# A change to a kernel

A Trainium2 kernel in raw Bass. Each change is traced through the code before it is run; then its result is given, and at the end why.

## The kernel

This version passes the check below.

~~~python
import concourse.bass as bass
from concourse import mybir
from contextlib import ExitStack
class Linear:
    def __init__(self, register, times, plus):
        self.register, self.times, self.plus = register, times, plus
    def __add__(self, k):
        return Linear(self.register, self.times, self.plus + k)
    def __sub__(self, k):
        return self + -k
    def __mul__(self, k):
        return Linear(self.register, self.times * k, self.plus * k)
    __radd__, __rmul__ = __add__, __mul__
def value(x):
    return x if isinstance(x, int) else x.register * x.times + x.plus
def build_cin_tower(nc, dense_ctx, ids, tables, W_top1, b_top1, W_top2, b_top2, W_top3, f0, f1, f2, out):
    fp32 = mybir.dt.float32
    fp32r = mybir.dt.float32r
    ALU = mybir.AluOpType
    ACT = mybir.ActivationFunctionType
    AX = mybir.AxisListType
    AP = bass.AP
    B, F = ids.shape
    D = tables[0].shape[1]
    M = f0.shape[1]
    P = 128
    CHUNKS = B // P
    GRP = 4
    DB = D // GRP
    N = P // GRP * D
    GROUPS = CHUNKS * GRP
    KK = 3
    SHIFTS = (F + 1) // 2
    T1 = -(-SHIFTS // KK)
    R1 = F * KK
    PARTS = ((0, 1), (1, 4), (4, T1))
    BF = 4
    BLOCKS = -(-F // BF)
    BY_ACT = (0, 3, 5, 8)
    BY_DVE = tuple(b for b in range(BLOCKS) if b not in BY_ACT)
    YBANKS = 5
    J = P // D
    U = P // J
    UG = U // GRP
    FB = F + 1
    H1, H2 = W_top1.shape[1], W_top2.shape[1]
    M1, M2 = H1 // P, H2 // P
    DC = dense_ctx.shape[1]
    LASTC = CHUNKS - 1
    GB = UG * BLOCKS
    ACTS = len(BY_ACT)
    SUMS = F - BF * ACTS
    JOINS = 5
    L1_PROD, L1_HIGH, L1_LOW, L1_MULTIPLY = ([4 * t + at for t in range(T1)] for at in (0, 2, 3, 8))
    X1_HIGH, X1_LOW = 33, 34
    LAG, TR_LAG = 1, 1
    CONTRACT_AT = ((2, 8, 14, 20), (56, 62, 68, 74), (82, 88, 94, 100), (122, 128, 134, 140))
    X0R_SECOND_AT, X0T_AT, X0R_FIRST_AT = 11, (86, 92, 98, 104), 150
    L3_FIELDS = 4
    L3_AT = tuple(26 + 2 * i for i in range(-(-F // L3_FIELDS)))
    TOP1_AT, TOP2_AT, TOP3_AT = (50, 51, 53, 54), (61, 63), 70
    DIAG_AT = ((22, 25, 28, 31), (75, 76, 77, 79), (101, 102, 104, 105), (142, 144, 147, 149))
    STORE_AT = (106, 107, 109, 111)
    GATHERS_FROM = 10
    PER_UNIT = 3
    x0_twice = nc.dram_tensor("x0_twice", [CHUNKS, GRP, 2 * F, N], fp32).ap()
    f0_fg = nc.dram_tensor("f0_fg", [F, 2 * F, M], fp32).ap()
    f0_gf = nc.dram_tensor("f0_gf", [F, 2 * F, M], fp32).ap()
    with ExitStack() as ctx:
        def sb(name, shape, dt=fp32):
            return ctx.enter_context(nc.sbuf_tensor(name, shape, dt))
        def ps(name, shape):
            return ctx.enter_context(nc.psum_tensor(name, shape, fp32))
        def sem(name):
            return ctx.enter_context(nc.semaphore(name))
        w1_high = sb("w1_high", [R1, T1, M], fp32r)
        w1_low = sb("w1_low", [R1, T1, M], fp32r)
        w2_high = sb("w2_high", [P, F, M], fp32r)
        w2_low = sb("w2_low", [P, F, M], fp32r)
        w3 = sb("w3", [P, F, M])
        wt1 = sb("wt1", [P, 3, H1])
        wt1_dense = sb("wt1_dense", [DC, H1])
        wt2 = sb("wt2", [P, M1, H2])
        wt3 = sb("wt3", [P, M2])
        bt1 = sb("bt1", [P, M1])
        bt2 = sb("bt2", [P, M2])
        ident = sb("ident", [P, P])
        own_sample = sb("own_sample", [P, J])
        own_shift = sb("own_shift", [R1, KK])
        keep = sb("keep", [R1, KK])
        ids_sb = sb("ids_sb", [P, F], mybir.dt.int32)
        emb = sb("emb", [P, F, D])
        dense_T = sb("dense_T", [DC, B])
        x0T = sb("x0T", [F, D * P])
        pair_a = sb("pair_a", [R1, N])
        pair_b = sb("pair_b", [R1, T1, N])
        prod = sb("prod", [R1, 2, N])
        prod_high = sb("prod_high", [R1, 2, N], fp32r)
        prod_low = sb("prod_low", [R1, 2, N], fp32r)
        x1_high = sb("x1_high", [P, 2, N], fp32r)
        x1_low = sb("x1_low", [P, 2, N], fp32r)
        scaled_y = sb("scaled_y", [P, 2, ACTS, BF, P])
        sum_y = sb("sum_y", [P, 2, BF, P])
        r1_part = sb("r1_part", [P, U, J])
        r1 = sb("r1", [P, P])
        x2T = sb("x2T", [P, 2, UG, P])
        x0R = sb("x0R", [P, U, FB])
        x0_diag = sb("x0_diag", [P, UG, J, FB])
        cross = sb("cross", [P, P, FB])
        r3 = sb("r3", [P, P])
        h1 = sb("h1", [P, M1, P])
        h2 = sb("h2", [P, M2, P])
        y_sb = sb("y_sb", [1, P])
        scaled_flat = scaled_y[:].rearrange("p a b c n -> p (a b c n)")
        f0_sb = scaled_flat[0:R1, 0:T1 * M].rearrange("p (c m) -> p c m", m=M)
        f0T_sb = scaled_flat[0:R1, T1 * M:2 * T1 * M].rearrange("p (c m) -> p c m", m=M)
        f1_sb = cross[:].rearrange("p b f -> p (b f)")[:, 0:F * M].rearrange("p (f m) -> p f m", m=M)
        dense_sb = x2T[:, 0, 0, :].rearrange("p (c k) -> p c k", k=DC)
        p_x1 = ps("p_x1", [P, N])
        p_y = [ps(f"p_y_{i}", [P, BF * P]) for i in range(YBANKS)]
        p_cross = ps("p_cross", [P, N])
        p_top = ps("p_top", [P, N])
        filter1_copied = sem("filter1_copied")
        filter1_in = sem("filter1_in")
        filter2_in = sem("filter2_in")
        filter3_in = sem("filter3_in")
        top_in = sem("top_in")
        dense_in = sem("dense_in")
        ids_in = sem("ids_in")
        gathered = sem("gathered")
        ident_ready = sem("ident_ready")
        setup_done = sem("setup_done")
        ones_set = sem("ones_set")
        x0_stored = [sem(f"x0_stored_{g}") for g in range(GRP)]
        pair_a_in = sem("pair_a_in")
        pair_b_in = [sem(f"pair_b_in_{i}") for i in range(len(PARTS))]
        weights_high = sem("weights_high")
        weights_split = sem("weights_split")
        prod_ready = sem("prod_ready")
        high_ready = sem("high_ready")
        low_ready = sem("low_ready")
        prod_used = sem("prod_used")
        x1_high_ready = sem("x1_high_ready")
        x1_low_ready = sem("x1_low_ready")
        y_ready = sem("y_ready")
        scaled = sem("scaled")
        summed = sem("summed")
        joined = sem("joined")
        parts_ready = sem("parts_ready")
        r1_ready = sem("r1_ready")
        tr_ready = sem("tr_ready")
        tr_evac = sem("tr_evac")
        diag_ready = sem("diag_ready")
        cross_summed = sem("cross_summed")
        cross_ready = sem("cross_ready")
        top_summed = sem("top_summed")
        top_evac = sem("top_evac")
        out_stored = sem("out_stored")
        def is_last(c, g):
            return isinstance(c, int) and c == LASTC and g == GRP - 1
        def group(c, g):
            return GRP * c + g
        def unit(c, g, u):
            return U * c + UG * g + u
        def after(c, g):
            return (c, g + 1) if g + 1 < GRP else (c + 1, 0)
        def before(c, g):
            return (c, g - 1) if g else (c - 1, GRP - 1)
        def place(x, ring):
            if isinstance(x, int):
                return x % ring
            assert x.times % ring == 0
            return x.plus % ring
        def x0T_bank(c, k):
            return p_y[k] if isinstance(c, int) and c == 0 else p_top
        def tr_x0T(c, k):
            return 6 * c + k
        def tr_x0R(c, k):
            return 6 * c + GRP + k
        def top_use(c, k):
            return 2 + 4 * c + k
        def wait(eng, semaphore, count):
            if not (isinstance(count, int) and count <= 0):
                eng.wait_ge(semaphore, value(count))
        def worked_out(eng, count):
            return count if isinstance(count, int) else eng.snap(eng.to_reg(value(count)))
        def chunks(eng, body, end):
            body(0)
            with eng.Fori(0, LASTC - 2) as before_c:
                body(Linear(before_c, 1, 1))
            body(LASTC - 1)
            body(LASTC)
            if end:
                end()
        def has_second_next(c):
            return isinstance(c, Linear) or c + 2 < CHUNKS
        block = ctx.enter_context(nc.Block())
        @block.sync
        def _(sp):
            sp.dma_start(ids_sb[:], ids[0:P, :]).then_inc(ids_in, 16)
            sp.dma_start(f0_fg[:, 0:F, :], f0.rearrange("(f g) m -> f g m", g=F)).then_inc(filter1_copied, 16)
            sp.dma_start(f0_fg[:, F:2 * F, :], f0.rearrange("(f g) m -> f g m", g=F)).then_inc(filter1_copied, 16)
            sp.dma_start(f0_gf[:, 0:F, :], f0.rearrange("(f g) m -> g f m", g=F)).then_inc(filter1_copied, 16)
            sp.dma_start(f0_gf[:, F:2 * F, :], f0.rearrange("(f g) m -> g f m", g=F)).then_inc(filter1_copied, 16)
            sp.dma_start(dense_sb, dense_ctx.rearrange("(c p) k -> p c k", p=P)).then_inc(dense_in, 16)
            sp.dma_start(f1_sb, f1.rearrange("(f g) m -> g f m", g=P)).then_inc(filter2_in, 16)
            sp.wait_ge(filter1_copied, 64)
            for dst, src in ((f0_sb, f0_fg), (f0T_sb, f0_gf)):
                sp.dma_start(dst, AP(tensor=src.tensor, offset=0,
                                     ap=[[(2 * F + 1) * M, F], [T1 * M, KK], [1, T1 * M]])).then_inc(filter1_in, 16)
            sp.dma_start(w3[:], AP(tensor=f2.tensor, offset=0,
                                   ap=[[M, P], [M * M, F], [1, M]])).then_inc(filter3_in, 16)
            sp.dma_start(wt1[:], W_top1[0:3 * P, :].rearrange("(k p) n -> p k n", p=P)).then_inc(top_in, 16)
            sp.dma_start(wt1_dense[:], W_top1[3 * P:3 * P + DC, :]).then_inc(top_in, 16)
            sp.dma_start(wt2[:], W_top2.rearrange("(k p) n -> p k n", p=P)).then_inc(top_in, 16)
            sp.dma_start(wt3[:], W_top3.rearrange("(k p) n -> p (k n)", p=P),
                         allow_slow_non_contiguous=True).then_inc(top_in, 16)
            sp.dma_start(bt1[:], b_top1.rearrange("(k p) -> p k", p=P),
                         allow_slow_non_contiguous=True).then_inc(top_in, 16)
            sp.dma_start(bt2[:], b_top2.rearrange("(k p) -> p k", p=P),
                         allow_slow_non_contiguous=True).then_inc(top_in, 16)
            def load_ids(c):
                sp.wait_ge(gathered, value(16 * F * c))
                sp.dma_start(ids_sb[:], AP(tensor=ids.tensor, offset=value(P * F * c),
                                           ap=[[F, P], [1, F]])).then_inc(ids_in, 16)
            def first_group(c, g):
                return isinstance(c, int) and c == 0 and g == 0
            def load_pair_b(c, g, part):
                lo, hi = PARTS[part]
                base = value((c * GRP + g) * (2 * F * N) + lo * N)
                stored = worked_out(sp, 16 * (c + 1))
                used = 0 if first_group(c, g) else worked_out(sp, T1 * group(*before(c, g)) + hi)
                sp.wait_ge(x0_stored[g], stored)
                if not first_group(c, g):
                    sp.wait_ge(prod_ready, used)
                sp.dma_start(pair_b[:, lo:hi, :].rearrange("p c n -> p (c n)"),
                             AP(tensor=x0_twice.tensor, offset=base,
                                ap=[[N, F], [T1 * N, KK], [1, (hi - lo) * N]])).then_inc(pair_b_in[part], 16)
            def load_pair_a(c, g):
                base = value((c * GRP + g) * (2 * F * N))
                stored = worked_out(sp, 16 * (c + 1))
                used = 0 if first_group(c, g) else worked_out(sp, T1 * group(c, g))
                sp.wait_ge(x0_stored[g], stored)
                if not first_group(c, g):
                    sp.wait_ge(prod_ready, used)
                sp.dma_start(pair_a[:], AP(tensor=x0_twice.tensor, offset=base,
                                           ap=[[N, F], [0, KK], [1, N]])).then_inc(pair_a_in, 16)
            def load_pairs(c, g):
                for part in range(len(PARTS) - 1):
                    load_pair_b(c, g, part)
                load_pair_a(c, g)
                load_pair_b(c, g, len(PARTS) - 1)
            load_ids(1)
            load_pair_a(0, 0)
            for part in range(len(PARTS)):
                load_pair_b(0, 0, part)
            load_pairs(0, 1)
            def body(c):
                for g in range(GRP):
                    if g == GRP - 1 and has_second_next(c):
                        load_ids(c + 2)
                    two_on = after(*after(c, g))
                    if not (isinstance(two_on[0], int) and two_on[0] >= CHUNKS):
                        load_pairs(*two_on)
            chunks(sp, body, None)
            sp.wait_ge(out_stored, 16 * CHUNKS)
        @block.gpsimd
        def _(pool):
            pool.memset(ident[:], 0.0).then_inc(ident_ready, 1)
            pool.wait_ge(ident_ready, 1)
            pool.affine_select(out=ident[:], in_=ident[:], compare_op=ALU.not_equal, fill=1.0, base=0,
                               pattern=[[-1, P]], channel_multiplier=1).then_inc(ident_ready, 1)
            def gather_waits(c):
                pool.wait_ge(ids_in, value(16 * (c + 1)))
                if not (isinstance(c, int) and c == 0):
                    pool.wait_ge(tr_ready, value(tr_x0T(c - 1, GRP - 1) + 1))
            def gather(fields):
                for f in fields:
                    pool.indirect_dma_start(emb[:, f, :], None, tables[f],
                                            bass.IndirectOffsetOnAxis(ap=ids_sb[:, f:f + 1], axis=0)
                                            ).then_inc(gathered, 16)
            def join(c, g, u):
                n = unit(c, g, u)
                blocks = scaled_y[:, u % 2]
                pool.wait_ge(scaled, value(ACTS * n + 3))
                pool.tensor_tensor(blocks[:, 1], blocks[:, 1], blocks[:, 2], ALU.add).then_inc(joined, 1)
                pool.wait_ge(scaled, value(ACTS * n + 4))
                pool.wait_ge(joined, value(JOINS * n + 1))
                pool.tensor_tensor(blocks[:, 1], blocks[:, 1], blocks[:, 3], ALU.add).then_inc(joined, 1)
                pool.wait_ge(summed, value(SUMS * (n + 1)))
                pool.wait_ge(joined, value(JOINS * n + 2))
                pool.tensor_tensor(blocks[:, 1], blocks[:, 1], sum_y[:, u % 2], ALU.add).then_inc(joined, 1)
                pool.wait_ge(joined, value(JOINS * n + 3))
                pool.tensor_tensor(blocks[:, 1, 0:2], blocks[:, 1, 0:2], blocks[:, 1, 2:4], ALU.add).then_inc(joined, 1)
                if UG * g + u == GATHERS_FROM and has_second_next(c):
                    gather_waits(c + 2)
                pool.wait_ge(joined, value(JOINS * n + 4))
                wait(pool, cross_summed, UG * (group(c, g) - 1))
                pool.tensor_tensor(x2T[:, g % 2, u, :], blocks[:, 1, 0, :], blocks[:, 1, 1, :],
                                   ALU.add).then_inc(joined, 1)
            gather_waits(0)
            gather(range(F))
            gather_waits(1)
            gather(range(PER_UNIT * (U - GATHERS_FROM)))
            def body(c):
                for i in range(U):
                    join(c, i // UG, i % UG)
                    if i >= GATHERS_FROM:
                        done, there = PER_UNIT * (i - GATHERS_FROM), has_second_next(c)
                    else:
                        done = PER_UNIT * (U - GATHERS_FROM + i)
                        there = not isinstance(c, int) or c < LASTC
                    if there:
                        gather(range(min(done, F), min(done + PER_UNIT, F)))
            chunks(pool, body, None)
        @block.vector
        def _(dve):
            dve.memset(x0R[:, :, F:FB], 1.0).then_inc(ones_set, 1)
            dve.wait_ge(ident_ready, 2)
            dve.reduce_sum(own_sample[:], ident[:].rearrange("p (d j) -> p j d", j=J), AX.X).then_inc(setup_done, 1)
            dve.reduce_sum(own_shift[:], ident[0:R1, 0:R1].rearrange("p (f k) -> p k f", k=KK),
                           AX.X).then_inc(setup_done, 1)
            dve.wait_ge(setup_done, 2)
            dve.tensor_scalar(keep[:], own_shift[:], -1.0, 1.0, ALU.mult, ALU.add).then_inc(setup_done, 1)
            dve.wait_ge(filter1_in, 32)
            dve.wait_ge(setup_done, 3)
            dve.tensor_scalar(f0T_sb[:, 0, :], f0T_sb[:, 0, :], keep[:, 0:1], None, ALU.mult).then_inc(setup_done, 1)
            dve.wait_ge(setup_done, 4)
            dve.tensor_tensor(f0_sb, f0_sb, f0T_sb, ALU.add).then_inc(setup_done, 1)
            dve.wait_ge(setup_done, 5)
            dve.tensor_scalar(f0_sb[:, T1 - 1, :], f0_sb[:, T1 - 1, :], keep[:, KK - 1:KK], None,
                              ALU.mult).then_inc(setup_done, 1)
            dve.wait_ge(setup_done, 6)
            for n, (low, whole, high) in enumerate(((w1_low, f0_sb, w1_high), (w2_low, f1_sb, w2_high))):
                dve.wait_ge(weights_high, n + 1)
                dve.tensor_tensor(low[:], whole, high[:].bitcast(fp32), ALU.subtract).then_inc(weights_split, 1)
            def form(c, g, t):
                n = T1 * group(c, g) + t
                if t == 0:
                    dve.wait_ge(pair_a_in, value(16 * (group(c, g) + 1)))
                for part in range(len(PARTS)):
                    if t == PARTS[part][0]:
                        dve.wait_ge(pair_b_in[part], value(16 * (group(c, g) + 1)))
                wait(dve, low_ready, n - 1)
                dve.tensor_tensor(prod[:, place(n, 2), :], pair_b[:, t, :], pair_a[:], ALU.mult).then_inc(prod_ready, 1)
            def low(c, g, t):
                n = T1 * group(c, g) + t
                dve.wait_ge(high_ready, value(n + 1))
                wait(dve, prod_used, n - 1)
                dve.tensor_tensor(prod_low[:, place(n, 2), :], prod[:, place(n, 2), :],
                                  prod_high[:, place(n, 2), :].bitcast(fp32), ALU.subtract).then_inc(low_ready, 1)
            def x1_in(c, g):
                dve.wait_ge(x1_high_ready, value(group(c, g) + 1))
                dve.tensor_tensor(x1_low[:, g % 2, :], p_x1[:], x1_high[:, g % 2, :].bitcast(fp32),
                                  ALU.subtract).then_inc(x1_low_ready, 1)
                dve.reduce_sum(r1_part[:, UG * g:UG * (g + 1), :],
                               p_x1[:].rearrange("p (u d j) -> p u j d", d=D, j=J), AX.X).then_inc(parts_ready, 1)
            def r1_out(c):
                dve.wait_ge(parts_ready, value(GRP * (c + 1)))
                if not (isinstance(c, int) and c == 0):
                    dve.wait_ge(top_summed, value(top_use(c - 1, 1) + 1))
                dve.tensor_copy(r1[:], r1_part[:].rearrange("p u j -> p (u j)")).then_inc(r1_ready, 1)
                dve.wait_ge(r1_ready, value(c + 1))
            def sum_block(c, g, u, b):
                n = unit(c, g, u)
                k = BLOCKS * u + b
                first = b == BY_DVE[0]
                dve.wait_ge(y_ready, value(GB * group(c, g) + k + 1))
                if first:
                    dve.wait_ge(scaled, value(ACTS * n + 1))
                    wait(dve, joined, JOINS * (n - 1))
                    if g % 2 == 0 and u == 0:
                        dve.wait_ge(tr_evac, value(tr_x0R(c, g // 2) + 1))
                for f in range(BF * b, min(BF * (b + 1), F)):
                    i = f % BF
                    at = BF * BY_DVE.index(b) + i
                    if not first:
                        dve.wait_ge(summed, value(SUMS * n + at - BF + 1))
                    dve.scalar_tensor_tensor(sum_y[:, u % 2, i, :], p_y[k % YBANKS][:, i * P:(i + 1) * P],
                                             x0R[:, UG * g + u, f:f + 1],
                                             scaled_y[:, u % 2, 0, i, :] if first else sum_y[:, u % 2, i, :],
                                             ALU.mult, ALU.add).then_inc(summed, 1)
            for t in range(T1):
                form(0, 0, t)
                if t:
                    low(0, 0, t - 1)
            low(0, 0, T1 - 1)
            x1_in(0, 0)
            def body(c):
                for g in range(GRP):
                    for k in range(GB):
                        if k % BLOCKS in BY_DVE:
                            sum_block(c, g, k // BLOCKS, k % BLOCKS)
                        if g == GRP - 1 and k == X1_LOW - 1:
                            r1_out(c)
                        if not is_last(c, g):
                            if k in L1_PROD:
                                form(*after(c, g), L1_PROD.index(k))
                            if k in L1_LOW:
                                low(*after(c, g), L1_LOW.index(k))
                            if k == X1_LOW:
                                x1_in(*after(c, g))
            chunks(dve, body, None)
        @block.scalar
        def _(act):
            def evac(dst, idx, src):
                act.wait_ge(tr_ready, value(idx + 1))
                act.activation(dst, src, ACT.Copy).then_inc(tr_evac, 1)
            def x0T_batch(c, k):
                if k == 0 and not (isinstance(c, int) and c == 0):
                    for g in range(GRP):
                        act.wait_ge(x0_stored[g], value(16 * c))
                evac(x0T[:].rearrange("f (u d j) -> f d u j", d=D, j=J)[:, DB * k:DB * (k + 1)], tr_x0T(c, k),
                     x0T_bank(c, k)[0:F, :].rearrange("f (d u j) -> f d u j", u=U, j=J))
            def x0_store(c, g):
                act.wait_ge(tr_evac, value(tr_x0T(c, GRP - 1) + 1))
                cols = slice(g * N, (g + 1) * N)
                base = (c * GRP + g) * (2 * F * N)
                act.dma_start(AP(tensor=x0_twice.tensor, offset=value(base), ap=[[N, F], [F * N, 2], [1, N]]),
                              x0T[:, cols].unsqueeze(1).broadcast_to([F, 2, N])).then_inc(x0_stored[g], 16)
            def x0R_batch(c, k):
                used = UG * 2 * (2 * (c - 1) + k + 1)
                wait(act, summed, SUMS * used)
                wait(act, scaled, ACTS * used)
                wait(act, diag_ready, J * 2 * (2 * (c - 1) + k + 1))
                evac(x0R[:, 8 * k:8 * k + 8, 0:F], tr_x0R(c, k),
                     p_top[:, 0:8 * FB].rearrange("p (u f) -> p u f", f=FB)[:, :, 0:F])
            def high(c, g, t):
                n = T1 * group(c, g) + t
                act.wait_ge(prod_ready, value(n + 1))
                wait(act, prod_used, n - 1)
                act.activation(prod_high[:, place(n, 2), :], prod[:, place(n, 2), :], ACT.Copy).then_inc(high_ready, 1)
            def x1_out(c, g):
                act.wait_ge(prod_used, value(T1 * (group(c, g) + 1)))
                wait(act, y_ready, GB * (group(c, g) - 1))
                act.activation(x1_high[:, g % 2, :], p_x1[:], ACT.Copy).then_inc(x1_high_ready, 1)
            def scale_block(c, g, u, b):
                n = unit(c, g, u)
                k = BLOCKS * u + b
                a = BY_ACT.index(b)
                act.wait_ge(y_ready, value(GB * group(c, g) + k + 1))
                if a == 0:
                    wait(act, joined, JOINS * (n - 1))
                    if g % 2 == 0 and u == 0:
                        act.wait_ge(tr_evac, value(tr_x0R(c, g // 2) + 1))
                for i in range(BF):
                    last = act.activation(scaled_y[:, u % 2, a, i, :], p_y[k % YBANKS][:, i * P:(i + 1) * P], ACT.Copy,
                                          scale=x0R[:, UG * g + u, BF * b + i:BF * b + i + 1])
                last.then_inc(scaled, 1)
            def diag(c, g, part):
                if g % 2 == 0 and part == 0:
                    act.wait_ge(tr_evac, value(tr_x0R(c, g // 2) + 1))
                for j in range(J // 4 * part, J // 4 * (part + 1)):
                    act.activation(x0_diag[:, :, j, :], x0R[:, UG * g:UG * (g + 1), :], ACT.Copy,
                                   scale=own_sample[:, j:j + 1]).then_inc(diag_ready, 1)
            def cross_out(c, g, units):
                for u in units:
                    act.wait_ge(cross_summed, value(UG * group(c, g) + u + 1))
                    at = J * (UG * g + u)
                    act.activation(cross[:, at:at + J, :].rearrange("p b f -> p (b f)"),
                                   p_cross[:, 0:J * FB], ACT.Copy).then_inc(cross_ready, 1)
            def r3_out(c):
                act.wait_ge(top_summed, value(top_use(c, 0) + 1))
                act.activation(r3[:], p_top[:, 0:P], ACT.Copy).then_inc(top_evac, 1)
            def h1_out(c):
                act.wait_ge(top_summed, value(top_use(c, 1) + 1))
                for m in range(M1):
                    last = act.activation(h1[:, m, :], p_top[:, m * P:(m + 1) * P], ACT.Relu, bias=bt1[:, m:m + 1])
                last.then_inc(top_evac, 1)
            def h2_out(c):
                act.wait_ge(top_summed, value(top_use(c, 2) + 1))
                for m in range(M2):
                    last = act.activation(h2[:, m, :], p_top[:, m * P:(m + 1) * P], ACT.Relu, bias=bt2[:, m:m + 1])
                last.then_inc(top_evac, 1)
            def y_out(c):
                act.wait_ge(top_summed, value(top_use(c, 3) + 1))
                act.activation(y_sb[:], p_top[0:1, 0:P], ACT.Copy).then_inc(top_evac, 1)
                act.wait_ge(top_evac, value(top_use(c, 3) + 1))
                act.dma_start(AP(tensor=out.tensor, offset=value(c * P), ap=[[P, 1], [1, P]]), y_sb[:]).then_inc(out_stored, 16)
            def evacuate(c, t):
                first = isinstance(c, int) and c == 0
                for k in range(GRP):
                    if t in CONTRACT_AT[k] and (k or not first):
                        cross_out(*before(c, k), (CONTRACT_AT[k].index(t),))
                if not first:
                    if t == L3_AT[-1]:
                        r3_out(c - 1)
                    if t == TOP1_AT[-1]:
                        act.wait_ge(top_in, 96)
                        h1_out(c - 1)
                    if t == TOP2_AT[-1]:
                        h2_out(c - 1)
                    if t == TOP3_AT:
                        y_out(c - 1)
            def evacuate_transposes(c, t):
                if t == X0R_SECOND_AT:
                    x0R_batch(c, 1)
                if not (isinstance(c, int) and c == LASTC):
                    if t in X0T_AT:
                        x0T_batch(c + 1, X0T_AT.index(t))
                    if t == X0R_FIRST_AT:
                        x0R_batch(c + 1, 0)
            for k in range(2):
                act.wait_ge(top_summed, k + 1)
                act.activation(dense_T[:, k * N:(k + 1) * N], p_top[0:DC, :], ACT.Copy).then_inc(top_evac, 1)
            act.wait_ge(setup_done, 6)
            act.activation(w1_high[:], f0_sb, ACT.Copy).then_inc(weights_high, 1)
            act.wait_ge(filter2_in, 16)
            act.activation(w2_high[:], f1_sb, ACT.Copy).then_inc(weights_high, 1)
            for k in range(GRP):
                x0T_batch(0, k)
            for g in range(GRP):
                x0_store(0, g)
            act.wait_ge(ones_set, 1)
            x0R_batch(0, 0)
            for t in range(T1):
                high(0, 0, t)
            x1_out(0, 0)
            act.wait_ge(weights_split, 2)
            def body(c):
                for g in range(GRP):
                    for k in range(GB):
                        t = GB * g + k
                        if k % BLOCKS in BY_ACT:
                            scale_block(c, g, k // BLOCKS, k % BLOCKS)
                        if not is_last(c, g):
                            if k in L1_HIGH:
                                high(*after(c, g), L1_HIGH.index(k))
                            if k == X1_HIGH:
                                x1_out(*after(c, g))
                        evacuate(c, t - LAG)
                        evacuate_transposes(c, t - TR_LAG)
                        if t in DIAG_AT[g]:
                            diag(c, g, DIAG_AT[g].index(t))
                        if t in STORE_AT and not (isinstance(c, int) and c == LASTC):
                            x0_store(c + 1, STORE_AT.index(t))
                if not (isinstance(c, int) and c == 0):
                    act.wait_ge(out_stored, value(16 * c))
            def end():
                cross_out(LASTC, GRP - 1, range(UG))
                r3_out(LASTC)
                h1_out(LASTC)
                h2_out(LASTC)
                y_out(LASTC)
            chunks(act, body, end)
        @block.tensor
        def _(pe):
            def x0T_waits(c, k):
                if k == 0:
                    pe.wait_ge(gathered, value(16 * F * (c + 1)))
                if not (isinstance(c, int) and c == 0):
                    if k == 0:
                        pe.wait_ge(top_evac, value(top_use(c - 1, 0)))
                    pe.wait_ge(tr_evac, value(tr_x0T(c, k)))
            def x0T_batch(c, k):
                for i in range(DB):
                    last = pe.transpose(x0T_bank(c, k)[0:F, i * P:(i + 1) * P], emb[:, :, DB * k + i], ident[:])
                last.then_inc(tr_ready, 1)
            def x0R_waits(c, k):
                pe.wait_ge(tr_evac, value(tr_x0T(c, GRP - 1) + 1))
                wait(pe, tr_evac, tr_x0R(c, k))
            def x0R_batch(c, k):
                for i in range(8):
                    u = 8 * k + i
                    last = pe.transpose(p_top[:, i * FB:i * FB + F], x0T[:, u * P:(u + 1) * P],
                                        ident[0:F, 0:F])
                last.then_inc(tr_ready, 1)
            def contract(c, g, units):
                for u in units:
                    n = unit(c, g, u)
                    if u == 0:
                        pe.wait_ge(diag_ready, value(J * (group(c, g) + 1)))
                    pe.wait_ge(joined, value(JOINS * (n + 1)))
                    wait(pe, cross_ready, n)
                    pe.matmul(p_cross[:, 0:J * FB], x2T[:, g % 2, u, :],
                              x0_diag[:, u, :, :].rearrange("p j f -> p (j f)"),
                              start=True, stop=True).then_inc(cross_summed, 1)
            def layer3(c, fields):
                for f in fields:
                    if f == 0:
                        pe.wait_ge(cross_ready, value(U * (c + 1)))
                        pe.wait_ge(filter3_in, 16)
                        pe.wait_ge(top_evac, value(top_use(c, 0)))
                        if not (isinstance(c, int) and c == LASTC):
                            pe.wait_ge(tr_evac, value(tr_x0R(c + 1, 1) + 1))
                    last = pe.matmul(p_top[:, 0:P], w3[:, f, :], cross[:, :, f], start=(f == 0), stop=(f == F - 1))
                    if f == F - 1:
                        last.then_inc(top_summed, 1)
            def top1(c, part):
                if part == 0:
                    pe.wait_ge(top_evac, value(top_use(c, 1)))
                    pe.wait_ge(r1_ready, value(c + 1))
                    pe.wait_ge(top_in, 96)
                cols = slice(part * P, (part + 1) * P)
                pe.matmul(p_top[:, cols], wt1[:, 0, cols], r1[:], start=True, stop=False)
                pe.matmul(p_top[:, cols], wt1[:, 1, cols], cross[:, :, F], start=False, stop=False)
                pe.matmul(p_top[:, cols], wt1[:, 2, cols], r3[:], start=False, stop=False)
                last = pe.matmul(p_top[:, cols], wt1_dense[:, cols], dense_T[:, bass.ds(value(c * P), P)],
                                 start=False, stop=True)
                if part == M1 - 1:
                    last.then_inc(top_summed, 1)
            def top2(c, part):
                if part == 0:
                    pe.wait_ge(top_evac, value(top_use(c, 2)))
                for k in range(M1):
                    last = pe.matmul(p_top[:, part * P:(part + 1) * P], wt2[:, k, part * P:(part + 1) * P], h1[:, k, :],
                                     start=(k == 0), stop=(k == M1 - 1))
                if part == M2 - 1:
                    last.then_inc(top_summed, 1)
            def top3(c):
                pe.wait_ge(top_evac, value(top_use(c, 3)))
                for k in range(M2):
                    last = pe.matmul(p_top[0:1, 0:P], wt3[:, k:k + 1], h2[:, k, :], start=(k == 0), stop=(k == M2 - 1))
                last.then_inc(top_summed, 1)
            def ahead(c, t):
                if t == X0R_SECOND_AT:
                    x0R_waits(c, 1)
                if isinstance(c, int) and c == LASTC:
                    return
                if t in X0T_AT:
                    x0T_waits(c + 1, X0T_AT.index(t))
                if t == X0R_FIRST_AT:
                    x0R_waits(c + 1, 0)
            def between(c, t):
                first = isinstance(c, int) and c == 0
                final = isinstance(c, int) and c == LASTC
                for k in range(GRP):
                    if t in CONTRACT_AT[k] and (k or not first):
                        contract(*before(c, k), (CONTRACT_AT[k].index(t),))
                if not first:
                    if t in L3_AT:
                        at = L3_FIELDS * L3_AT.index(t)
                        layer3(c - 1, range(at, min(at + L3_FIELDS, F)))
                    if t in TOP1_AT:
                        top1(c - 1, TOP1_AT.index(t))
                    if t in TOP2_AT:
                        top2(c - 1, TOP2_AT.index(t))
                    if t == TOP3_AT:
                        top3(c - 1)
                if t == X0R_SECOND_AT:
                    x0R_batch(c, 1)
                if not final:
                    if t in X0T_AT:
                        x0T_batch(c + 1, X0T_AT.index(t))
                    if t == X0R_FIRST_AT:
                        x0R_batch(c + 1, 0)
            def layer1(c, g, t):
                n = T1 * group(c, g) + t
                at = place(n, 2)
                if t == 0:
                    wait(pe, parts_ready, group(c, g))
                pe.wait_ge(low_ready, value(n + 1))
                pe.matmul(p_x1[:], w1_high[:, t, :], prod_high[:, at, :], start=(t == 0), stop=False)
                pe.matmul(p_x1[:], w1_low[:, t, :], prod_high[:, at, :], start=False, stop=False)
                pe.matmul(p_x1[:], w1_high[:, t, :], prod_low[:, at, :], start=False,
                          stop=(t == T1 - 1)).then_inc(prod_used, 1)
            def layer2(c, g, u, b):
                k = BLOCKS * u + b
                if k == 0:
                    pe.wait_ge(x1_low_ready, value(group(c, g) + 1))
                if not (isinstance(c, int) and GB * group(c, g) + k < YBANKS):
                    back = U * BLOCKS + BLOCKS * UG * g + k - YBANKS
                    n, old = U * (c - 1) + back // BLOCKS, back % BLOCKS
                    if old in BY_ACT:
                        pe.wait_ge(scaled, value(ACTS * n + BY_ACT.index(old) + 1))
                    else:
                        pe.wait_ge(summed, value(SUMS * n + min(BF * (BY_DVE.index(old) + 1), SUMS)))
                columns = slice(u * P, (u + 1) * P)
                fields = slice(BF * b, min(BF * (b + 1), F))
                bank = p_y[k % YBANKS][:, 0:(fields.stop - fields.start) * P]
                high, low = (w[:, fields, :].rearrange("p f m -> p (f m)") for w in (w2_high, w2_low))
                pe.matmul(bank, x1_high[:, g % 2, columns], high, start=True, stop=False)
                pe.matmul(bank, x1_high[:, g % 2, columns], low, start=False, stop=False)
                ahead(c, GB * g + k)
                pe.matmul(bank, x1_low[:, g % 2, columns], high, start=False, stop=True).then_inc(y_ready, 1)
            pe.wait_ge(ident_ready, 2)
            pe.wait_ge(dense_in, 16)
            for k in range(2):
                wait(pe, top_evac, k)
                for i in range(4):
                    last = pe.transpose(p_top[0:DC, i * P:(i + 1) * P], dense_sb[:, 4 * k + i, :], ident[:])
                last.then_inc(top_summed, 1)
            for k in range(GRP):
                x0T_waits(0, k)
                x0T_batch(0, k)
            pe.wait_ge(top_evac, 2)
            x0R_waits(0, 0)
            x0R_batch(0, 0)
            pe.wait_ge(weights_split, 2)
            for t in range(T1):
                layer1(0, 0, t)
            def body(c):
                for g in range(GRP):
                    for k in range(GB):
                        layer2(c, g, k // BLOCKS, k % BLOCKS)
                        if k in L1_MULTIPLY and not is_last(c, g):
                            layer1(*after(c, g), L1_MULTIPLY.index(k))
                        between(c, GB * g + k)
            def end():
                contract(LASTC, GRP - 1, range(UG))
                layer3(LASTC, range(F))
                for part in range(M1):
                    top1(LASTC, part)
                for part in range(M2):
                    top2(LASTC, part)
                top3(LASTC)
            chunks(pe, body, end)
def kernel(**inputs):
    import numpy as np
    import concourse.bacc as bacc
    from concourse.bass_utils import run_bass_kernel_spmd
    nc = bacc.Bacc("TRN2", target_bir_lowering=False, num_devices=1)
    arrays, handles = {}, {}
    for name, value in inputs.items():
        a = np.ascontiguousarray(value)
        arrays[f"in_{name}"] = a
        handles[name] = nc.dram_tensor(f"in_{name}", a.shape, mybir.dt.from_np(a.dtype), kind="ExternalInput").ap()
    batch, fields = inputs["ids"].shape
    out = nc.dram_tensor("out", (batch, 1), mybir.dt.float32, kind="ExternalOutput").ap()
    build_cin_tower(nc, handles["dense_ctx"], handles["ids"], [handles[f"tbl_{f}"] for f in range(fields)],
                    handles["W_top1"], handles["b_top1"], handles["W_top2"], handles["b_top2"], handles["W_top3"],
                    handles["L0_rec_f0"], handles["L0_rec_f1"], handles["L0_rec_f2"], out)
    r = run_bass_kernel_spmd(nc, [arrays], core_ids=[0])
    return r.results[0]["out"]
~~~

## The check

Each version is built for the chip and then run in the instruction-level simulator with its race detector on. The run must end, and the outputs must be finite and agree with the reference within bounds. A version can fail by a data race, a semaphore race, a deadlock, NaN or inf, wrong values, a read of memory that it has not written, or a refusal by the build. The simulator fills memory that was never written with NaN and refuses most reads of bytes that still belong to an earlier tile.

## Change 1, to the kernel above

~~~diff
--- before.py
+++ after.py
@@ -54,13 +54,14 @@
     L1_PROD, L1_HIGH, L1_LOW, L1_MULTIPLY = ([4 * t + at for t in range(T1)] for at in (0, 2, 3, 8))
     X1_HIGH, X1_LOW = 33, 34
     LAG, TR_LAG = 1, 1
-    CONTRACT_AT = ((2, 8, 14, 20), (56, 62, 68, 74), (82, 88, 94, 100), (122, 128, 134, 140))
+    CONTRACT_AT = ((8, 14, 20, 26), (62, 68, 74, 79), (88, 94, 100, 106), (128, 134, 140, 146))
     X0R_SECOND_AT, X0T_AT, X0R_FIRST_AT = 11, (86, 92, 98, 104), 150
     L3_FIELDS = 4
-    L3_AT = tuple(26 + 2 * i for i in range(-(-F // L3_FIELDS)))
-    TOP1_AT, TOP2_AT, TOP3_AT = (50, 51, 53, 54), (61, 63), 70
-    DIAG_AT = ((22, 25, 28, 31), (75, 76, 77, 79), (101, 102, 104, 105), (142, 144, 147, 149))
+    L3_AT = tuple(32 + 2 * i for i in range(-(-F // L3_FIELDS)))
+    TOP1_AT, TOP2_AT, TOP3_AT = (55, 57, 58, 60), (66, 67), 73
+    DIAG_AT = ((29, 31, 34, 37), (80, 81, 82, 83), (107, 110, 112, 115), (147, 149, 152, 155))
     STORE_AT = (106, 107, 109, 111)
+    X2T_HIGH_BEFORE, X2T_LOW_BEFORE, X0R_LOW_AFTER = 7, 6, 2
     GATHERS_FROM = 10
     PER_UNIT = 3
     x0_twice = nc.dram_tensor("x0_twice", [CHUNKS, GRP, 2 * F, N], fp32).ap()
@@ -104,8 +105,13 @@
         r1_part = sb("r1_part", [P, U, J])
         r1 = sb("r1", [P, P])
         x2T = sb("x2T", [P, 2, UG, P])
+        x2T_high = sb("x2T_high", [P, 2, P], fp32r)
+        x2T_low = sb("x2T_low", [P, 2, P], fp32r)
         x0R = sb("x0R", [P, U, FB])
-        x0_diag = sb("x0_diag", [P, UG, J, FB])
+        x0R_high = sb("x0R_high", [P, U // 2, FB], fp32r)
+        x0R_low = sb("x0R_low", [P, U, FB])
+        diag_high = sb("diag_high", [P, UG, J, FB], fp32r)
+        diag_low = sb("diag_low", [P, UG, J, FB], fp32r)
         cross = sb("cross", [P, P, FB])
         r3 = sb("r3", [P, P])
         h1 = sb("h1", [P, M1, P])
@@ -150,6 +156,10 @@
         r1_ready = sem("r1_ready")
         tr_ready = sem("tr_ready")
         tr_evac = sem("tr_evac")
+        x2T_high_ready = sem("x2T_high_ready")
+        x2T_low_ready = sem("x2T_low_ready")
+        x0R_high_ready = sem("x0R_high_ready")
+        x0R_low_ready = sem("x0R_low_ready")
         diag_ready = sem("diag_ready")
         cross_summed = sem("cross_summed")
         cross_ready = sem("cross_ready")
@@ -355,6 +365,14 @@
                                   ALU.subtract).then_inc(x1_low_ready, 1)
                 dve.reduce_sum(r1_part[:, UG * g:UG * (g + 1), :],
                                p_x1[:].rearrange("p (u d j) -> p u j d", d=D, j=J), AX.X).then_inc(parts_ready, 1)
+            def x2T_in(c, g, u):
+                dve.wait_ge(x2T_high_ready, value(unit(c, g, u) + 1))
+                dve.tensor_tensor(x2T_low[:, u % 2, :], x2T[:, g % 2, u, :], x2T_high[:, u % 2, :].bitcast(fp32),
+                                  ALU.subtract).then_inc(x2T_low_ready, 1)
+            def x0R_in(c, k):
+                dve.wait_ge(x0R_high_ready, value(2 * c + k + 1))
+                dve.tensor_tensor(x0R_low[:, 8 * k:8 * k + 8, :], x0R[:, 8 * k:8 * k + 8, :],
+                                  x0R_high[:].bitcast(fp32), ALU.subtract).then_inc(x0R_low_ready, 1)
             def r1_out(c):
                 dve.wait_ge(parts_ready, value(GRP * (c + 1)))
                 if not (isinstance(c, int) and c == 0):
@@ -386,11 +404,20 @@
                     low(0, 0, t - 1)
             low(0, 0, T1 - 1)
             x1_in(0, 0)
+            x0R_in(0, 0)
             def body(c):
                 for g in range(GRP):
                     for k in range(GB):
+                        t = GB * g + k
                         if k % BLOCKS in BY_DVE:
                             sum_block(c, g, k // BLOCKS, k % BLOCKS)
+                        for i in range(GRP):
+                            if t + X2T_LOW_BEFORE in CONTRACT_AT[i] and (i or not (isinstance(c, int) and c == 0)):
+                                x2T_in(*before(c, i), CONTRACT_AT[i].index(t + X2T_LOW_BEFORE))
+                        if t == X0R_SECOND_AT + X0R_LOW_AFTER:
+                            x0R_in(c, 1)
+                        if t == X0R_FIRST_AT + X0R_LOW_AFTER and not (isinstance(c, int) and c == LASTC):
+                            x0R_in(c + 1, 0)
                         if g == GRP - 1 and k == X1_LOW - 1:
                             r1_out(c)
                         if not is_last(c, g):
@@ -400,7 +427,10 @@
                                 low(*after(c, g), L1_LOW.index(k))
                             if k == X1_LOW:
                                 x1_in(*after(c, g))
-            chunks(dve, body, None)
+            def end():
+                for u in range(UG):
+                    x2T_in(LASTC, GRP - 1, u)
+            chunks(dve, body, end)
         @block.scalar
         def _(act):
             def evac(dst, idx, src):
@@ -422,9 +452,12 @@
                 used = UG * 2 * (2 * (c - 1) + k + 1)
                 wait(act, summed, SUMS * used)
                 wait(act, scaled, ACTS * used)
-                wait(act, diag_ready, J * 2 * (2 * (c - 1) + k + 1))
+                wait(act, diag_ready, 2 * J * 2 * (2 * (c - 1) + k + 1))
                 evac(x0R[:, 8 * k:8 * k + 8, 0:F], tr_x0R(c, k),
                      p_top[:, 0:8 * FB].rearrange("p (u f) -> p u f", f=FB)[:, :, 0:F])
+                wait(act, x0R_low_ready, 2 * c + k)
+                act.wait_ge(tr_evac, value(tr_x0R(c, k) + 1))
+                act.activation(x0R_high[:], x0R[:, 8 * k:8 * k + 8, :], ACT.Copy).then_inc(x0R_high_ready, 1)
             def high(c, g, t):
                 n = T1 * group(c, g) + t
                 act.wait_ge(prod_ready, value(n + 1))
@@ -447,12 +480,18 @@
                     last = act.activation(scaled_y[:, u % 2, a, i, :], p_y[k % YBANKS][:, i * P:(i + 1) * P], ACT.Copy,
                                           scale=x0R[:, UG * g + u, BF * b + i:BF * b + i + 1])
                 last.then_inc(scaled, 1)
+            def x2T_out(c, g, u):
+                n = unit(c, g, u)
+                act.wait_ge(joined, value(JOINS * (n + 1)))
+                wait(act, cross_summed, n - 1)
+                act.activation(x2T_high[:, u % 2, :], x2T[:, g % 2, u, :], ACT.Copy).then_inc(x2T_high_ready, 1)
             def diag(c, g, part):
                 if g % 2 == 0 and part == 0:
-                    act.wait_ge(tr_evac, value(tr_x0R(c, g // 2) + 1))
+                    act.wait_ge(x0R_low_ready, value(2 * c + g // 2 + 1))
                 for j in range(J // 4 * part, J // 4 * (part + 1)):
-                    act.activation(x0_diag[:, :, j, :], x0R[:, UG * g:UG * (g + 1), :], ACT.Copy,
-                                   scale=own_sample[:, j:j + 1]).then_inc(diag_ready, 1)
+                    for parts, whole in ((diag_high, x0R), (diag_low, x0R_low)):
+                        act.activation(parts[:, :, j, :], whole[:, UG * g:UG * (g + 1), :], ACT.Copy,
+                                       scale=own_sample[:, j:j + 1]).then_inc(diag_ready, 1)
             def cross_out(c, g, units):
                 for u in units:
                     act.wait_ge(cross_summed, value(UG * group(c, g) + u + 1))
@@ -523,6 +562,9 @@
                         t = GB * g + k
                         if k % BLOCKS in BY_ACT:
                             scale_block(c, g, k // BLOCKS, k % BLOCKS)
+                        for i in range(GRP):
+                            if t + X2T_HIGH_BEFORE in CONTRACT_AT[i] and (i or not (isinstance(c, int) and c == 0)):
+                                x2T_out(*before(c, i), CONTRACT_AT[i].index(t + X2T_HIGH_BEFORE))
                         if not is_last(c, g):
                             if k in L1_HIGH:
                                 high(*after(c, g), L1_HIGH.index(k))
@@ -537,7 +579,11 @@
                 if not (isinstance(c, int) and c == 0):
                     act.wait_ge(out_stored, value(16 * c))
             def end():
-                cross_out(LASTC, GRP - 1, range(UG))
+                for u in range(UG):
+                    x2T_out(LASTC, GRP - 1, u)
+                    if u:
+                        cross_out(LASTC, GRP - 1, (u - 1,))
+                cross_out(LASTC, GRP - 1, (UG - 1,))
                 r3_out(LASTC)
                 h1_out(LASTC)
                 h2_out(LASTC)
@@ -569,12 +615,14 @@
                 for u in units:
                     n = unit(c, g, u)
                     if u == 0:
-                        pe.wait_ge(diag_ready, value(J * (group(c, g) + 1)))
-                    pe.wait_ge(joined, value(JOINS * (n + 1)))
+                        pe.wait_ge(diag_ready, value(2 * J * (group(c, g) + 1)))
+                    pe.wait_ge(x2T_low_ready, value(n + 1))
                     wait(pe, cross_ready, n)
-                    pe.matmul(p_cross[:, 0:J * FB], x2T[:, g % 2, u, :],
-                              x0_diag[:, u, :, :].rearrange("p j f -> p (j f)"),
-                              start=True, stop=True).then_inc(cross_summed, 1)
+                    high, low = (x0[:, u, :, :].rearrange("p j f -> p (j f)") for x0 in (diag_high, diag_low))
+                    bank = p_cross[:, 0:J * FB]
+                    pe.matmul(bank, x2T_high[:, u % 2, :], high, start=True, stop=False)
+                    pe.matmul(bank, x2T_high[:, u % 2, :], low, start=False, stop=False)
+                    pe.matmul(bank, x2T_low[:, u % 2, :], high, start=False, stop=True).then_inc(cross_summed, 1)
             def layer3(c, fields):
                 for f in fields:
                     if f == 0:
~~~

### Trace

1. The diff, hunk by hunk.
- Constants: `CONTRACT_AT`, `L3_AT`, `TOP1_AT`, `TOP2_AT`, `TOP3_AT` and `DIAG_AT` move later. `X2T_HIGH_BEFORE` = 7, `X2T_LOW_BEFORE` = 6 and `X0R_LOW_AFTER` = 2 are new.
- Buffers: `x2T_high`, `x2T_low`, `x0R_high`, `x0R_low`, `diag_high` and `diag_low` are added, and `x0_diag` goes.
- Semaphores: four ready counters are added.
- VectorE: `x2T_in` and `x0R_in` are added, called before the loop, in the body and in a new `end`.
- ScalarE: `x0R_batch` also writes `x0R_high`; `x2T_out` is new; `diag` writes two parts, so `diag_ready` rises twice as fast; `end` interleaves `x2T_out` with `cross_out`.
- TensorE: `contract` becomes three fp32r matmuls into `p_cross`, waiting for `2 * J * (group + 1)` and for `x2T_low_ready`.

2. Sizes. `p_x1` is `[P, N]` and one bank holds 512 fp32. With `N = P // GRP * D`, D = 16 fills it, giving J = 8, U = 16, UG = 4. F is inferred from the masking in the set-up: `f0_sb[:, T1 - 1, :]` times `keep[:, KK - 1:KK]` zeroes exactly one slot of the `T1 * KK` shifts. So one slot must be spare, `T1 * 3 - SHIFTS` = 1. With `R1 = 3 * F` at most 128, F = 39 gives SHIFTS = 20, T1 = 7, 21 slots, R1 = 117. F = 33 also leaves one slot, but then GB = 36, the last t is 143, and `X0R_FIRST_AT` = 150 would never be reached. So F = 39 is likely, with BLOCKS = 10, GB = 40, FB = 40, and t runs from 0 to 159.

3. SBUF. Growth per partition: `x2T_high` and `x2T_low` 1024 each, `x0R_high` 8*40*4 = 1280, `x0R_low` 2560, and `diag_high` plus `diag_low` 10240 in place of 5120. The net is 11008 bytes. The old tensors come to about 189600 with H1 = 512, H2 = 256 and B = 1024 (from the lengths of `TOP1_AT` and `TOP2_AT` and from two dense transposes of four chunks). About 200600 lies below the roughly 208 KiB usable that the Trainium skill's SBUF page gives, with about 12 KB spare.

4. The operands of the new matmuls. `high` is 8*40 = 320 columns, 1280 bytes, inside one bank. All four operands are fp32r tensors written by ScalarE or VectorE, as `x1_high` and `x1_low` are. Start is set on the first matmul only and stop on the last, and nothing else uses `p_cross`, so the accumulation group is alone in its bank.

5. Does ScalarE read x0R before its own copy has landed? `act.wait_ge(tr_evac, value(tr_x0R(c, k) + 1))` stands between the evacuation and the `x0R_high` copy. The column of ones comes from `ones_set`, awaited before the first batch. The overwrite of the single `x0R_high` waits for `x0R_low_ready` 2c + k: for (0,0) that is 0 and is skipped, for (0,1) it is 1, for (7,1) it is 15. `x0R_in(0, 0)` supplies the first. This is closed.

6. Is `x0R_low` overwritten while `diag` reads it? `x0R_in(c, k)` waits for `x0R_high_ready`, which ScalarE raises only after `diag_ready` reaches `2 * J * 2 * (2 * (c - 1) + k + 1)`. For (1,0) that is 32, two full groups of 16 instructions, provided that each group's `diag` is issued.

7. Is each group's `diag` issued? The unchanged ScalarE loop has `t = GB * g + k` and `if t in DIAG_AT[g]: diag(c, g, DIAG_AT[g].index(t))`. The lookup is tied to g, so each tuple must lie within its own group's range of t.
- g = 0 covers t 0..39; (29, 31, 34, 37) is inside.
- g = 1 covers t 40..79; (80, 81, 82, 83) is wholly outside.
- g = 2 covers 80..119; (107, 110, 112, 115) is inside.
- g = 3 covers 120..159; (147, 149, 152, 155) is inside.
At t = 80 the loop has g = 2 and tests `DIAG_AT[2]`, which does not hold 80. So `diag(c, 1, part)` is never emitted in any chunk. The former tuple (75, 76, 77, 79) did lie in 40..79.

8. Does another instruction bring `diag_ready` to the needed count? In chunk 0, `diag(0, 0)` makes 4 parts × 2 j × 2 = 16. On TensorE, `CONTRACT_AT[1]` at 62, 68, 74 and 79 contracts group (0,0), needing 16, which is met. At t = 88, `between` calls `contract(0, 1, (0,))`, and u = 0 waits for `diag_ready` ≥ 2*8*(1 + 1) = 32. Only `diag(0, 2)` at t = 107 to 115 could raise 16 to 32.

9. Does ScalarE reach t = 107? At t = 89 it calls `evacuate(c, 88)`, where 88 is in `CONTRACT_AT[2]`, so `cross_out(0, 1, (0,))` waits for `cross_summed` ≥ 4*1 + 0 + 1 = 5. Group 0's four contracts give 4. The fifth increment is carried by the matmul behind TensorE's wait for 32. Each stream issues its instructions in order, so neither gets past: TensorE needs ScalarE's t = 107, and ScalarE at t = 89 needs TensorE's t = 88. The other engines do not touch `diag_ready` or `cross_summed`. The cycle is closed and independent of timing.

10. Is there an earlier stop before t = 88? `x2T_out(0, 0, u)` on ScalarE falls at 55, 61, 67 and 72, `x2T_in` on VectorE at 56, 62, 68 and 73, and the contracts at 62, 68, 74 and 79, so each follows its producer. For group (0,1), `x2T_out` of unit 0 falls at t = 81 and `x2T_in` at 82. `x0R_in(0, 1)` at t = 13 follows ScalarE's batch at t = 12. The first `diag` waits for `x0R_low_ready` 1, given before the loop. Nothing stops sooner.

11. The double buffers of x2T parts. `x2T_out` waits for `cross_summed` ≥ n - 1, so unit n - 2, which used the same `u % 2` slot, has been contracted. `x2T_in` follows through `x2T_high_ready`, which covers `x2T_low` too. GpSimd's overwrite of `x2T` waits for `UG * (group - 1)`, later than both readers. These are ordered.

12. Diag overwrites by the groups that are issued: `cross_out` of the previous group's unit 3 runs at t = 27, 107 and 147, ahead of the diag at 29, 107 and 147, since `evacuate` precedes `diag` in the loop body. These hold.

13. Weighing. The new arithmetic, buffers and waits check out. The moved `DIAG_AT[1]` lies just past the end of its group, so a quarter of the diag work is never issued. In chunk 0 TensorE should stop at the contract of group 1 waiting for 32 with 16 given, and ScalarE on `cross_summed` 5 with 4 given. This happens on every schedule and precedes any output, so a deadlock is forecast.

Verdict before the run: it deadlocks (chance of passing: 3 in 100).

### Result

The version deadlocked.

~~~text
DeadlockException: Deadlock detected!
simulate(): machine quiescent with 6 timeline(s) still parked — deadlock:
  Core 0: PE waits for ACT, ACT waits for PE.
  The program has branches, so an instruction said to be still to come may never run.
  Core 0: PE is stuck at I-10380 (EventSemaphore, just before kernel.py:623): diag_ready (Sem139) is 16 and must be >= 32. ACT I-7470 (Activation, kernel.py:493) would add 1, but comes 52 instructions after I-7396, where ACT is stuck; 175 more instructions would add to it.
  Core 0: ACT is stuck at I-7396 (Activation, kernel.py:499): cross_summed (Sem140) is 4 and must be >= 5. PE I-10383 (Matmult, kernel.py:625) would add 1, but comes 3 instructions after I-10380, where PE is stuck; 59 more instructions would add to it.
  Core 0: PL is stuck at I-773 (EventSemaphore, just before kernel.py:302): summed (Sem129) is 204 and must be >= 207. DVE I-2604 (TensorScalarPtr, kernel.py:397) would add 1, but comes 1 instruction after I-2603, where DVE is stuck; 1267 more instructions would add to it.
  Core 0: DVE is stuck at I-2603 (EventSemaphore, just before kernel.py:397): y_ready (Sem127) is 89 and must be >= 90. PE I-10387 (Matmult, kernel.py:723) would add 1, but comes 6 instructions after I-10380, where PE is stuck; 550 more instructions would add to it.
  Core 0: SP is stuck at I-116 (EventSemaphore, just before kernel.py:246): x0_stored_0 (Sem111) is 16 and must be >= 32. ACT I-7466 (DMACopy, kernel.py:449) would add 16, but comes 50 instructions after I-7396, where ACT is stuck; 2 more instructions would add to it.
~~~

## Trying a fix

Steps 7 to 9: with `DIAG_AT[1]` past group 1, PE awaits `diag_ready` 32 at 16, ACT `cross_summed` 5 at 4. Pulling the tuple back would overwrite parts before the contract at 79, so every group's tuple must be looked up by t.

~~~diff
--- before.py
+++ after.py
@@ -573,6 +573,7 @@
                         evacuate(c, t - LAG)
                         evacuate_transposes(c, t - TR_LAG)
-                        if t in DIAG_AT[g]:
-                            diag(c, g, DIAG_AT[g].index(t))
+                        for i in range(GRP):
+                            if t in DIAG_AT[i]:
+                                diag(c, i, DIAG_AT[i].index(t))
                         if t in STORE_AT and not (isinstance(c, int) and c == LASTC):
                             x0_store(c + 1, STORE_AT.index(t))
~~~

Group 1's `diag` now runs at 80 to 83, after `cross_out` of group 0's last unit at 80 and before the contract at 88, so `diag_ready` reaches 32. The tuples are disjoint, giving 64 increments a chunk as the waits count. No buffer grows. The remaining risk is a race or a numeric fault in later groups that the deadlock hid; the `x0R` and `x2T` waits traced through all chunks show none. Chance of passing: 88 in 100.

The patched version passed the check.

The pass confirms the lookup by t, the only hunk tried; the patched version was not run on a chip. The patch cures the fault and keeps all of change 1, adding no wait. The cause's "every group's tuple must be looked up by t" is too strong: only group 1's slots lie outside their group's range, and contracts moved earlier could also have left room within it.

## Why change 1 failed

A slot is met only if the test that reads its tuple runs at that t. `if t in DIAG_AT[g]` ties tuple and iteration to one g, and `t = GB * g + k` lets group g visit only its own 40 values. In the first passing kernel (75, 76, 77, 79) lay inside group 1's 40 to 79, behind the `cross_out` of group 0's last unit, which came at t = 75. `CONTRACT_AT` has no such limit, since its users go through all four tuples with k or i.

A chip should hang too, since every instruction that could meet TensorE's wait lies behind ScalarE's own wait on TensorE; not run.

The trace in hindsight. A clause of step 9 is wrong against the code: GpSimd does touch `cross_summed`, since `join` waits on it. It never raises it, so the cycle stands. In step 4, "nothing else uses `p_cross`" is also wrong: `cross_out` reads it. TensorE's wait on `cross_ready` keeps that read ahead of the next unit's matmuls, and no other matmul writes the bank, so the conclusion about the accumulation group holds. Steps 7 to 9 decided the case, and the run bears them out. Step 2 inferred F = 39 from the masking, since the input shapes are not printed. The message supports it: `summed` 207 is 23 × 9, and SUMS = 39 − 16 = 23. The patched version settles the doubts over space, fp32r operands and double buffers in steps 3 to 6 and 10 to 12, as far as the check goes.

To carry over. When a schedule constant moves in a table indexed by a loop's group, check that every slot still lies in the range of t which that group's own iterations visit; a slot outside it drops the work without any error, and a wait that counts on it can then hang.
